# Vector-shift tail of the output path: GpSimd order of root, close and finish around the Laplacian steps, and ScalarE seeding of the rotating PSUM accumulators

A Trainium2 kernel in raw Bass, reviewed for correctness before it was run.

## The reference

~~~python
import numpy as np
import jax
import jax.numpy as jnp
def _softmax(x, axis=-1):
    return jax.nn.softmax(x, axis=axis)
def _gelu(x):
    return jax.nn.gelu(x, approximate=True)
def _silu(x):
    return jax.nn.silu(x)
def _sigmoid(x):
    return jax.nn.sigmoid(x)
def _layernorm(x, axis=-1, eps=1e-05):
    m = jnp.mean(x, axis=axis, keepdims=True)
    v = jnp.var(x, axis=axis, keepdims=True)
    return (x - m) / jnp.sqrt(v + eps)
def _scatter_add(tgt, idx, src, axis=0):
    return tgt.at[idx].add(src)
def _segment_sum(src, seg, n):
    return jax.ops.segment_sum(src, seg, n)
kernel_name = 'mk_cond_resid_d4_seqx_r2_d25dea'
def setup_inputs(seed: int=0):
    np.random.seed(seed)
    _w = jnp.asarray
    def _rec_inputs():
        import jax
        import jax.numpy as jnp
        _rk = jax.random.key(seed)
        x = 0.5 + 0.2887 * jax.random.normal(jax.random.fold_in(_rk, 1), (8, 1024, 512), jnp.float32)
        _lenS = 1024 - jax.random.randint(jax.random.fold_in(_rk, 7), (8,), 0, max(1, 1024 // 4) + 1, jnp.int32)
        _lenS2 = 1024 - jax.random.randint(jax.random.fold_in(_rk, 8), (8,), 0, max(1, 1024 // 4) + 1, jnp.int32)
        condB_zX = jax.random.uniform(jax.random.fold_in(_rk, 11), (8,), jnp.float32, 0.0, 0.983423)
        condB_zY = jax.random.uniform(jax.random.fold_in(_rk, 12), (8,), jnp.float32, 0.0, 0.979075)
        condB_zR = jax.random.uniform(jax.random.fold_in(_rk, 13), (8,), jnp.float32, 0.0, 0.9968)
        itok_B_0_2 = jax.random.randint(jax.random.fold_in(_rk, 14), (8,), 0, 3, jnp.int32)
        itok_B_0_7 = jax.random.randint(jax.random.fold_in(_rk, 15), (8,), 0, 8, jnp.int32)
        itok_B_0_6 = jax.random.randint(jax.random.fold_in(_rk, 16), (8,), 0, 7, jnp.int32)
        return (x, condB_zX, condB_zY, condB_zR, itok_B_0_2, itok_B_0_7, itok_B_0_6)
    x, condB_zX, condB_zY, condB_zR, itok_B_0_2, itok_B_0_7, itok_B_0_6 = _rec_inputs()
    def _L0_cond_setup():
        import jax, jax.numpy as jnp
        import numpy as np
        key = jax.random.key(seed)
        k1, k2, k3, k4 = jax.random.split(key, 4)
        B, H, W = (64, 512, 512)
        return {'y': jax.random.uniform(k1, (B, H, W), dtype=jnp.float32), 'zX': jax.random.uniform(k2, (B, 1), dtype=jnp.float32), 'zY': jax.random.uniform(k3, (B, 1), dtype=jnp.float32), 'zR': jax.random.uniform(k4, (B, 1), dtype=jnp.float32), 'dx': 1, 'dy': 1}
    _L0_cond_all = _L0_cond_setup()
    _L0_cond_in = {k: v for k, v in _L0_cond_all.items() if k in ()}
    del _L0_cond_all
    def _L1_cond_setup():
        import jax, jax.numpy as jnp
        import numpy as np
        NEG_INF = -1e+30
        key = jax.random.key(seed)
        k1, k2, k3, k4, k5 = jax.random.split(key, 5)
        B, S, D, A = (16, 512, 512, 128)
        hidden = jax.random.normal(k1, (B, S, D), dtype=jnp.float32)
        W1 = jax.random.normal(k2, (D, A), dtype=jnp.float32) / np.sqrt(D)
        b1 = jax.random.normal(k3, (A,), dtype=jnp.float32) * 0.01
        v = jax.random.normal(k4, (A,), dtype=jnp.float32) / np.sqrt(A)
        prompt_type_ids = jax.random.randint(k5, (B,), 0, 3, dtype=jnp.int32)
        return {'hidden': hidden, 'W1': W1, 'b1': b1, 'v': v, 'prompt_type_ids': prompt_type_ids}
    _L1_cond_all = _L1_cond_setup()
    _L1_cond_in = {k: v for k, v in _L1_cond_all.items() if k in ('W1', 'b1', 'v')}
    del _L1_cond_all
    def _L2_cond_setup():
        import jax, jax.numpy as jnp
        import numpy as np
        S, O, H = (8, 512, 512)
        B, N = (32, 256)
        key = jax.random.key(seed)
        k1, k2, k3, k4 = jax.random.split(key, 4)
        x = jax.random.normal(k1, (B, N, H), dtype=jnp.float32)
        subject_id = jax.random.randint(k2, (B,), 0, S)
        wbound = jnp.sqrt(2.0 / 6.0) * jnp.sqrt(3.0 / H)
        weight = jax.random.uniform(k3, (S, O, H), minval=-wbound, maxval=wbound, dtype=jnp.float32)
        bbound = 1.0 / jnp.sqrt(H)
        bias = jax.random.uniform(k4, (S, O), minval=-bbound, maxval=bbound, dtype=jnp.float32)
        return {'x': x, 'subject_id': subject_id, 'weight': weight, 'bias': bias}
    _L2_cond_all = _L2_cond_setup()
    _L2_cond_in = {k: v for k, v in _L2_cond_all.items() if k in ('weight', 'bias')}
    del _L2_cond_all
    def _L3_cond_setup():
        import jax, jax.numpy as jnp
        import numpy as np
        N_PROFILES = 8
        HIDDEN = 512
        BOTTLENECK = 128
        EPS = 1e-05
        key = jax.random.key(seed)
        ks = jax.random.split(key, 8)
        B, S, H, K, P = (16, 1024, HIDDEN, BOTTLENECK, N_PROFILES)
        down_w = jax.random.normal(ks[0], (P, H, K), dtype=jnp.float32) * (1.0 / np.sqrt(H))
        down_b = jax.random.normal(ks[1], (P, K), dtype=jnp.float32) * 0.01
        up_w = jax.random.normal(ks[2], (P, K, H), dtype=jnp.float32) * (1.0 / np.sqrt(K))
        up_b = jax.random.normal(ks[3], (P, H), dtype=jnp.float32) * 0.01
        ln_g = jnp.ones((P, H), dtype=jnp.float32)
        ln_b = jnp.zeros((P, H), dtype=jnp.float32)
        hidden = jax.random.normal(ks[4], (B, S, H), dtype=jnp.float32)
        profile_ids = jax.random.randint(ks[5], (B,), 0, P)
        return {'hidden': hidden, 'profile_ids': profile_ids, 'down_w': down_w, 'down_b': down_b, 'up_w': up_w, 'up_b': up_b, 'ln_g': ln_g, 'ln_b': ln_b}
    _L3_cond_all = _L3_cond_setup()
    _L3_cond_in = {k: v for k, v in _L3_cond_all.items() if k in ('down_w', 'down_b', 'up_w', 'up_b', 'ln_g', 'ln_b')}
    del _L3_cond_all
    return {'x': x, 'condB_zX': condB_zX, 'condB_zY': condB_zY, 'condB_zR': condB_zR, 'itok_B_0_2': itok_B_0_2, 'itok_B_0_7': itok_B_0_7, 'itok_B_0_6': itok_B_0_6, 'L1_cond_W1': _L1_cond_in['W1'], 'L1_cond_b1': _L1_cond_in['b1'], 'L1_cond_v': _L1_cond_in['v'], 'L2_cond_weight': _L2_cond_in['weight'], 'L2_cond_bias': _L2_cond_in['bias'], 'L3_cond_down_w': _L3_cond_in['down_w'], 'L3_cond_down_b': _L3_cond_in['down_b'], 'L3_cond_up_w': _L3_cond_in['up_w'], 'L3_cond_up_b': _L3_cond_in['up_b'], 'L3_cond_ln_g': _L3_cond_in['ln_g'], 'L3_cond_ln_b': _L3_cond_in['ln_b']}
def reference(x, condB_zX, condB_zY, condB_zR, itok_B_0_2, itok_B_0_7, itok_B_0_6, L1_cond_W1, L1_cond_b1, L1_cond_v, L2_cond_weight, L2_cond_bias, L3_cond_down_w, L3_cond_down_b, L3_cond_up_w, L3_cond_up_b, L3_cond_ln_g, L3_cond_ln_b):
    import jax
    import jax.numpy as jnp
    def _L0_cond_ref(y, zX, zY, zR, dx, dy):
        import jax, jax.numpy as jnp
        import numpy as np
        yp_x = jnp.pad(y, ((0, 0), (0, 0), (1, 1)), mode='reflect')
        lap_x = (yp_x[:, :, :-2] - 2.0 * y + yp_x[:, :, 2:]) / (dx * dx)
        yp_y = jnp.pad(y, ((0, 0), (1, 1), (0, 0)), mode='reflect')
        lap_y = (yp_y[:, :-2, :] - 2.0 * y + yp_y[:, 2:, :]) / (dy * dy)
        du_dt = zX[:, :, None] * lap_x + zY[:, :, None] * lap_y + zR[:, :, None] * y * (1.0 - y)
        return du_dt
    def _L1_cond_ref(hidden, W1, b1, v, prompt_type_ids):
        import jax, jax.numpy as jnp
        import numpy as np
        NEG_INF = -1e+30
        B, S, D = hidden.shape
        attn_in = jnp.tanh(jnp.einsum('bsd,da->bsa', hidden, W1) + b1)
        scores = jnp.einsum('bsa,a->bs', attn_in, v)
        idx = jnp.arange(S)
        j = idx[:, None]
        l = idx[None, :]
        prefix_m = l <= j
        postfix_m = l >= j
        cloze_m = l != j
        pt = prompt_type_ids[:, None, None]
        mask = jnp.where(pt == 0, prefix_m[None], jnp.where(pt == 1, postfix_m[None], cloze_m[None]))
        masked_scores = jnp.where(mask, scores[:, None, :], NEG_INF)
        p = jax.nn.softmax(masked_scores, axis=-1)
        cnt = jnp.sum(mask, axis=-1).astype(hidden.dtype)
        pooled = jnp.einsum('bjl,bld->bjd', p, hidden) / cnt[..., None]
        return pooled
    def _L2_cond_ref(x, subject_id, weight, bias):
        import jax, jax.numpy as jnp
        import numpy as np
        S, O, H = (8, 512, 512)
        B, N = (32, 256)
        W = weight[subject_id]
        b = bias[subject_id]
        y = jnp.einsum('bnh,boh->bno', x, W) + b[:, None, :]
        return y
    def _L3_cond_ref(hidden, profile_ids, down_w, down_b, up_w, up_b, ln_g, ln_b):
        import jax, jax.numpy as jnp
        import numpy as np
        N_PROFILES = 8
        HIDDEN = 512
        BOTTLENECK = 128
        EPS = 1e-05
        Wd = down_w[profile_ids]
        bd = down_b[profile_ids][:, None]
        Wu = up_w[profile_ids]
        bu = up_b[profile_ids][:, None]
        g = ln_g[profile_ids][:, None]
        b = ln_b[profile_ids][:, None]
        z = jax.nn.relu(jnp.einsum('bsh,bhk->bsk', hidden, Wd) + bd)
        y = hidden + jnp.einsum('bsk,bkh->bsh', z, Wu) + bu
        mu = jnp.mean(y, axis=-1, keepdims=True)
        var = jnp.mean(jnp.square(y - mu), axis=-1, keepdims=True)
        return (y - mu) * jax.lax.rsqrt(var + EPS) * g + b
    x = x + _L0_cond_ref(x, condB_zX[:, None], condB_zY[:, None], condB_zR[:, None], 1, 1)
    x = x + _L1_cond_ref(x, L1_cond_W1, L1_cond_b1, L1_cond_v, itok_B_0_2)
    x = x + _L2_cond_ref(x, itok_B_0_7, L2_cond_weight, L2_cond_bias)
    x = x + _L3_cond_ref(x, itok_B_0_6, L3_cond_down_w, L3_cond_down_b, L3_cond_up_w, L3_cond_up_b, L3_cond_ln_g, L3_cond_ln_b)
    return x
_drawn_inputs = setup_inputs
def setup_inputs(seed=0):
    import zlib
    import numpy as np
    out = dict(_drawn_inputs(seed))
    spreads = {'L3_cond_ln_g': (1.0, 0.2), 'L3_cond_ln_b': (0.0, 0.1)}
    factors = {'L1_cond_W1': 8.0,
     'L1_cond_b1': 8.0,
     'L1_cond_v': 8.0,
     'L3_cond_down_b': 8.0,
     'L3_cond_up_b': 7.821}
    for name, (base, spread) in spreads.items():
        noise = np.random.default_rng([zlib.crc32(name.encode()), seed]).standard_normal(out[name].shape)
        drawn = base * np.exp(spread * noise) if base else spread * noise
        out[name] = jnp.asarray(drawn.astype(out[name].dtype))
    for name, factor in factors.items():
        out[name] = (out[name] * factor).astype(out[name].dtype)
    return out
~~~

## The kernel before

This version failed with a data race:

~~~text
RaceCondition: Single-core race (core 0)
WRITE(y0) without proper synchronization with prior op READ(y0) which is Activation instruction #72, but this WRITE is only synchronized with Activation instructions through #68.
Prior Instruction I-4975 : ACT Activation wait:S[delta_ps]>=1 out=[dt.float32@delta_set:[[512, 128], [1, 512]]] in=[dt.float32@y0_set:[[512, 128], [1, 512]], 0, 1, 0] func=ActivationFunctionType.Identity  update:S[delta_kept]++1
Current Instruction I-4978 : ACT Activation wait:S[y_free]>=9 out=[dt.float32@y0_set:[[512, 128], [1, 512]]] in=[dt.float32@bias_all_set:[[512, 128], [1, 512]], 0, 1, 0] func=ActivationFunctionType.Identity  update:S[y_seeded]++1
~~~

Parts that the change does not touch are left out, as marked.

~~~python
from contextlib import ExitStack
import numpy as np
import concourse.bass as bass
from concourse import mybir
F32 = mybir.dt.float32
F32R = mybir.dt.float32r
I32 = mybir.dt.int32
ALU = mybir.AluOpType
ACT = mybir.ActivationFunctionType
AX = mybir.AxisListType
P = 128
BIG = -1.0e30
EPS = 1e-5
TABLE = 7
Z_X, Z_Y, CENTRE, MINUS_R, IS_PREFIX, IS_POSTFIX, IS_CLOZE = range(7)
def wait_past(eng, sem, count):
    if isinstance(count, int) and count <= 0:
        return
    eng.wait_ge(sem, count)
class Chain:
    def __init__(self, sem, per_batch):
        self.sem, self.per_batch, self.n = sem, per_batch, 0
# ... lines 23 to 30 left out
def build(nc, x, condB_zX, condB_zY, condB_zR, itok_B_0_2, itok_B_0_7, itok_B_0_6,
          L1_W1, L1_b1, L1_v, L2_w, L2_b, L3_dw, L3_db, L3_uw, L3_ub, L3_g, L3_b, out):
    B, S, D = x.shape
    A = L1_W1.shape[1]
    NJ = S // P
    KD = D // P
    NC = NJ // 2
    NSUB, NPROF = L2_w.shape[0], L3_dw.shape[0]
    assert A == P and NJ == 8 and KD == 4
    HALF = S // 2
    NB = NJ * NJ
    MASK = P + NB + NJ
    YB, XB, OB = 3, 2, 4
    with ExitStack() as ctx:
        def sb(name, shape, dt=F32):
            return ctx.enter_context(nc.sbuf_tensor(name, shape, dt))
        def ps(name, cols):
            return ctx.enter_context(nc.psum_tensor(name, [P, cols], F32))
        def sem(name):
            return ctx.enter_context(nc.semaphore(name))
# ... lines 51 to 61 left out
        table = sb("table", [P, TABLE, B])
        xn = sb("xn", [P, NC, 2, D + 2])
        xu = sb("xu", [P, NC, 2, D])
        xd = sb("xd", [P, 2, 2, D])
        cur = sb("cur", [P, TABLE])
# ... lines 67 to 76 left out
        for q in range(2):
            with nc.sbuf_tensor(f"x1t{q}", [P, KD, S], F32) as a:
                x1t.append(a)
            x2l.append(sb(f"x2l{q}", [P, KD, S], F32R))
            with nc.sbuf_tensor(f"x1{q}", [P, KD, NJ, P], F32) as a:
# ... lines 82 to 116 left out
        NF = 5
        front_ps = ctx.enter_context(nc.psum_tensor("front_ps", [P, NF, 512], F32))
# ... lines 119 to 123 left out
        W_PARTS = ((0, 1), (2,), (3,))
        w_ps = (pair_b, cbank, cbank)
        SN, ZG = cbank[:, 0:NJ], cbank[:, NJ:2 * NJ]
        BZ = pair_a[:, 512:513]
        GROUPS = ((0, 3), (3, 6), (6, 8))
        GROUP_BANK = ((0, 1, 2), (3, 4, 2))
        GROUP_ORDER = (2, 0, 1)
        NG = len(GROUPS)
# ... lines 132 to 135 left out
        MI = cols(NJ)
        MDIAG, MCAR, M, NEGM = cols(NJ), cols(NJ), cols(NJ), cols(NJ)
        KM = cols(NB)
        ARG = cols(2 * NJ + NB)
        EX = cols(2 * NJ + NB)
        E_ROW, KAP, ALH = EX[:, 0:NJ], EX[:, NJ:NJ + NB], EX[:, NJ + NB:]
        ZD, CC, ZT, RZ, AL = cols(NJ), cols((KD + 1) * NJ), cols(NJ), cols(NJ), cols(NJ)
# ... lines 143 to 160 left out
        scaled_rows = sem("scaled_rows")
        around = sem("around")
        own_done = sem("own_done")
        l0_done = sem("l0_done")
# ... lines 165 to 208 left out
        delta_ps = sem("delta_ps")
        delta_kept = sem("delta_kept")
        shifted = sem("shifted")
        y_seeded = sem("y_seeded")
# ... lines 213 to 225 left out
        pool_own = sem("pool_own")
        x_loaded = [sem(f"x_loaded{c}") for c in range(NC)]
        below_added = [sem(f"below_added{c}") for c in range(NC)]
        base_stored = [sem(f"base_stored{i}") for i in range(XB)]
        stored = [sem(f"stored{i}") for i in range(OB)]
        CREDIT = NJ
        LAST, FIRST_LAST = B - 1, 2
        SEEDED = (1, 3, 4, 5, 6, 7)
        CONST_DMAS, SCALAR_DMAS, CONST_MADE = 3, 4, 3
        X_DMAS = [5] + [2] * (NC - 1)
        BELOW_DMAS = [1] * (NC - 1) + [4]
# ... lines 237 to 251 left out
        def _(sp):
# ... lines 253 to 273 left out
            def load_x(n, c):
                r0, size = c * 2 * P, 2 * P
                wait_past(sp, l0_done, NC * (n - 1) + c + 1)
                def get(dst, lo, hi):
                    src = x[bass.ds(n, 1), lo:hi, :]
# ... lines 279 to 294 left out
            def load_rows(n):
# ... lines 296 to 298 left out
                sp.wait_ge(table_made, 1)
                shift_first = (L3_ub, L3_b) if n == LAST else (L3_b, L3_ub)
                for i, (a, token_value) in enumerate(((shift_first[0], profile), (shift_first[1], profile),
                                                      (L2_b, subject))):
# ... lines 303 to 326 left out
            def load(n, q):
                load_rows(n)
                load_linear(n)
                load_scale(n, q)
                for c in range(NC):
                    load_x(n + 1, c)
            load_scalars()
# ... lines 334 to 342 left out
            load_scale(0, 0)
            for c in range(NC):
                sp.wait_ge(rows_summed, 2 * c + 2)
                load_x(1, c)
# ... lines 347 to 352 left out
        def _(pool):
# ... lines 354 to 389 left out
            def add_below(m, c):
                r0, size = c * 2 * P, 2 * P
                pool.wait_ge(x_loaded[c], 16 * X_DMAS[c] * m + 16)
                def add(dst, lo, hi):
# ... lines 394 to 396 left out
                    else:
                        src = src.rearrange("b p d -> p (b d)")
                    pool.dma_start(dst, src, accum_op=ALU.add).then_inc(below_added[c], 16)
                if c == NC - 1:
                    add(xu[:, c, 0, :], r0 + 1, r0 + 1 + P)
                    add(xu[0:112, c, 1, :], r0 + P + 1, r0 + P + 113)
                    add(xu[112:P - 1, c, 1, :], r0 + P + 113, S)
                    add(xu[P - 1:P, c, 1, :], S - 2, S - 1)
                else:
                    add(xu[:, c, :, :], r0 + 1, r0 + 1 + size)
            def left_and_right(m, c):
                pool.wait_ge(halo, NC * m + c + 1)
                wait_past(pool, l0_done, NC * m + c - 1)
                pool.tensor_tensor(xd[:, c % 2, :, :], xn[:, c, :, 0:D], xn[:, c, :, 2:D + 2],
                                   ALU.add).then_inc(pool_a, 1)
            def first_left_and_right(c):
                pool.wait_ge(halo, c + 1)
                wait_past(pool, scaled_rows, c - 1)
                pool.tensor_tensor(xd[:, c % 2, :, :], xn[:, c, :, 0:D], xn[:, c, :, 2:D + 2],
                                   ALU.add).then_inc(pool_a, 1)
            def bias_rest(n, q):
                pool.wait_ge(wul_ready, n + 1)
                pool.wait_ge(bias_h, n + 1)
                rest = bias[P // 2:P, q, :]
                pool.tensor_tensor(rest, rows[P // 2:P, :], rest.bitcast(F32),
                                   ALU.subtract).then_inc(bias_ready, 1)
                pool.wait_ge(bias_ready, n + 1)
            def root(b, t):
                r = t % OB
                pool.wait_ge(ve_ready, NJ * b + t + 1)
                pool.tensor_tensor(rstd[:, r:r + 1], ve[:, r:r + 1], minus_half[:, :],
                                   ALU.pow).then_inc(rstd_ready, 1)
            def close(b, t):
                o = o_sb[:, t % OB, :]
                pool.wait_ge(scaled, NJ * b + t + 1)
                pool.wait_ge(delta_kept, b + 1)
                pool.tensor_tensor(o, o, delta[:, :], ALU.add).then_inc(shifted, 1)
            def finish(b, t):
                pool.wait_ge(scaled if b == LAST else shifted, NJ * b + t + 1)
                pool.wait_ge(base_stored[t % XB], 16 * (NJ // XB * b + t // XB) + 32)
                pool.dma_start(out[bass.ds(b, 1), blk(t), :].rearrange("b p d -> p (b d)"),
                               o_sb[:, t % OB, :], accum_op=ALU.add).then_inc(stored[t % OB], 16)
            def left_and_right_behind(m, c):
                pool.wait_ge(around, NC * (m - 1) + c)
                left_and_right(m, c)
            def rest_up(n, q):
                pool.wait_ge(wuh_ready, n + 1)
                pool.tensor_tensor(wul[:, q, :], wu[:, :], wuh[:, q, :].bitcast(F32),
                                   ALU.subtract).then_inc(wul_ready, 1)
            def rest_x2(n, q, k):
                assert k < KD - 1
                pool.wait_ge(x2h_ready, KD * n + k + 1)
                pool.wait_ge(x2s, NG * (KD * n + k + 1))
                pool.tensor_tensor(x2l[q][:, k, :], x2f[:, k % 2, :], x2h[q][:, k, :].bitcast(F32),
                                   ALU.subtract).then_inc(x2l_ready, 1)
            def program(b, n, m, q):
                if n is None and m is None:
                    root(b, 1)
                    finish(b, 0)
                    root(b, 2)
                    finish(b, 1)
                    for t in range(3, NJ):
                        root(b, t)
                    return
                if n is None and b is None:
                    for c in range(NC):
                        first_left_and_right(c)
                    constants()
                    pool.wait_ge(rows_summed, NJ)
                    open_slots()
                    rest_up(m, 1 - q)
                    bias_rest(m, 1 - q)
                    return
                if b is not None:
                    root(b, 1)
                if m is not None:
                    add_below(m, 0)
                    add_below(m, 1)
                    add_below(m, 2)
                    add_below(m, 3)
                if b is not None:
                    finish(b, 0)
                    close(b, 1)
                    root(b, 2)
                if m is not None:
                    left_and_right(m, 0)
                if b is not None:
                    finish(b, 1)
                    root(b, 3)
                    close(b, 2)
                if m is not None:
                    left_and_right_behind(m, 1)
                if n is not None:
                    rest_x2(n, q, 0)
                if b is not None:
                    finish(b, 2)
                    close(b, 3)
                    root(b, 4)
                if n is not None:
                    rest_x2(n, q, 1)
                if b is not None:
                    finish(b, 3)
                    close(b, 4)
                if n is not None:
                    rest_x2(n, q, 2)
                if b is not None:
                    finish(b, 4)
                    root(b, 5)
                if m is not None:
                    left_and_right(m, 2)
                    pool.wait_ge(around, NC * (m - 1) + 2)
                if b is not None:
                    close(b, 5)
                    root(b, 6)
                    finish(b, 5)
                if m is not None:
                    left_and_right(m, 3)
                if b is not None:
                    root(b, 7)
                if m is not None:
                    pool.wait_ge(l0_done, NC * m + NC)
                if b is not None:
                    close(b, 6)
                    finish(b, 6)
                    close(b, 7)
                    finish(b, 7)
                if n is not None:
                    root(n, 0)
                if m is not None:
                    rest_up(m, 1 - q)
                    bias_rest(m, 1 - q)
                if n is not None and n != LAST:
                    close(n, 0)
            def open_slots():
                for slot in range(OB):
                    pool.dma_start(o_sb[0:1, slot, :], L3_g[0:1, :]).then_inc(stored[slot], 16)
            diagonals()
            run(pool, program)
        @block.tensor
        def _(pe):
            mm = pe.matmul
            def split_product(dst, parts, first, last):
                for q, (lhs, rhs) in enumerate(parts):
                    ins = mm(dst, lhs, rhs, start=first and q == 0, stop=last and q == len(parts) - 1,
                             skip_group_check=True)
                return ins
            def transpose_x1(n, q, c):
                pe.wait_ge(l0_done, NC * n + c + 1)
                wait_past(pe, *((wtl_ready, 3 * n - 2), (zf_ready, 4 * n), (x1t_ready, NC * n + 1),
                                (x1t_ready, NC * n + 2))[c])
                pair = (pair_b, pair_a)[c % 2]
                for k in range(KD):
                    for j in range(2):
                        ins = pe.transpose(pair[:, k * 2 * P + j * P:k * 2 * P + (j + 1) * P],
                                           x1[q][:, k, 2 * c + j, :], ident[:, :])
                ins.then_inc(xt_ps, 1)
            def sum_rows(t):
                pe.wait_ge(x_loaded[t // 2], 16)
                if t >= 4:
                    pe.wait_ge(rows_taken, (1, 2, 3, 5)[t - 4])
                mm(row_ps[t], beside, xn[:, t // 2, t % 2, 1:D + 1], start=True, stop=False, skip_group_check=True)
                if t == 0:
                    pe.wait_ge(ends_made, 1)
                    pe.wait_ge(edges_in, 64)
                mm(row_ps[t], ends[:, t, :], edges, start=False, stop=True, skip_group_check=True
                   ).then_inc(rows_summed, 1)
            def score_hidden(n, q, h):
                pe.wait_ge(x1t_ready, NC * n + 2 * h + 2)
                if h == 0:
                    wait_past(pe, x2s, KD * NG * n)
                    wait_past(pe, wtl_ready, 3 * n)
                for k in range(KD):
                    ins = mm(hidden_ps[h], w1[:, k, :], x1t[q][:, k, half(h)],
                             start=k == 0, stop=k == KD - 1)
                ins.then_inc(h_ps, 1)
            def spread_scores(n, h):
                pe.wait_ge(th_ready, 2 * n + h + 1)
                pe.wait_ge(x1t_ready, NC * n + 3)
                mm(pair_b[:, half(h)], v_col[:, 0:1].to_broadcast([P, P]), th[:, half(h)], start=True, stop=True
                   ).then_inc(sc_ps, 1)
            def scores_by_row(n):
                pe.wait_ge(th_ready, 2 * n + 2)
                for j in range(NJ):
                    ins = mm(SN[:, j:j + 1], th[:, blk(j)], v_col[:, :], start=True, stop=True)
                ins.then_inc(sn_ps, 1)
            def down_through_w(n):
                pe.wait_ge(wn_ready, n + 1)
                pe.wait_ge(th_ready, 2 * n + 2)
                for hb in range(KD):
                    for ob in range(KD):
                        ins = mm(pair_a[:, blk(hb)], wn[:, ob, blk(hb)], wd[:, ob, :],
                                 start=ob == 0, stop=ob == KD - 1)
                ins.then_inc(v_ps, 1)
                for ob in range(KD):
                    ins = mm(BZ, wd[:, ob, :], b_col[:, ob:ob + 1], start=ob == 0, stop=ob == KD - 1)
                ins.then_inc(bz_ps, 1)
            def block_sums(n):
                pe.wait_ge(ex_ready, n + 1)
                mm(ZG, ones[:, :], E_ROW, start=True, stop=True).then_inc(g_ps, 1)
            def transpose_w(n, part):
                if part == 0:
                    pe.wait_ge(x2s, KD * NG * (n + 1))
                for hb in W_PARTS[part]:
                    if hb == 3:
                        pe.wait_ge(wtl_ready, 3 * n + 2)
                    for ob in range(KD):
                        ins = pe.transpose(w_ps[part][:, (hb - W_PARTS[part][0]) * D + ob * P:
                                                      (hb - W_PARTS[part][0]) * D + (ob + 1) * P],
                                           wn[:, ob, blk(hb)], ident[:, :])
                ins.then_inc(wt_ps, 1)
            def transpose_p(n, h):
                pe.wait_ge(pn_ready, 2 * n + h + 1)
                pe.wait_ge(vl_ready, n + 1)
                pe.wait_ge(bz_ready, n + 1)
                for j in range(4 * h, 4 * h + 4):
                    ins = pe.transpose(pair_a[:, blk(j)], pn[:, blk(j)], ident[:, :])
                ins.then_inc(pt_ps, 1)
            def transpose_alpha(n):
                pe.wait_ge(al_ready, n + 1)
                pe.wait_ge(sb_read, 2 * n + 2)
                for j in range(NJ):
                    ins = pe.transpose(pair_b[:, blk(j)], AL[:, j:j + 1].to_broadcast([P, P]), ident[:, :])
                ins.then_inc(al_ps, 1)
            def pool_blocks(n, q, k, groups):
                for g in groups:
                    j0, j1 = GROUPS[g]
                    last = [NG * u + GROUP_ORDER.index(v) for u in range(k) for v in range(NG)
                            if GROUP_BANK[u % 2][v] == GROUP_BANK[k % 2][g]]
                    if last:
                        pe.wait_ge(x2s, KD * NG * n + max(last) + 1)
                    elif k == 0 and g < 2:
                        pe.wait_ge(pt_ready, 2 * n + g + 1)
                    else:
# ... lines 630 to 648 left out
            def linear(b, q, t):
# ... lines 650 to 659 left out
                for k in range(KD):
                    if t == 0 and k != 1:
                        pe.wait_ge(wtl_ready, 3 * b + (1, 1, 2, 3)[k])
                    ins = split_product(y[:, :], (
# ... lines 664 to 674 left out
            def adapter_up(b, q, t):
# ... lines 676 to 679 left out
                if t % (NJ // 2) == 0:
                    pe.wait_ge(zl_ready, 2 * b + t // (NJ // 2) + 1)
                if b == LAST:
                    mm(y[:, :], rows_on[:, 1, :], bias[:, q, :], start=False, stop=False, skip_group_check=True)
                ins = split_product(y[:, :], (
# ... lines 685 to 687 left out
            def program(b, n, m, q):
                if n is None and m is None:
                    adapter_up(b, 1 - q, 3)
                    linear(b, 1 - q, 4)
# ... lines 692 to 698 left out
                    return
                if n is None and b is None:
                    pe.wait_ge(dve_setup, 1)
                    for _ in range(3):
# ... lines 703 to 777 left out
                if m is not None:
                    score_hidden(m, 1 - q, 1)
                    spread_scores(m, 0)
                if n is not None and n != LAST:
                    spread_delta(n, q)
                if m is not None:
                    spread_scores(m, 1)
                    scores_by_row(m)
                    down_through_w(m)
                    block_sums(m)
                if n is not None:
                    linear(n, q, 2)
                    linear(n, q, 3)
                    adapter_up(n, q, 2)
                if m is not None:
                    transpose_p(m, 0)
            run(pe, program)
        @block.scalar
        def _(act):
            def copy(dst, src):
                return act.activation(dst, src, ACT.Identity)
            def reflect(m, c):
                act.wait_ge(x_loaded[c], 16 * X_DMAS[c] * m + 16)
                copy(xn[:, c, :, 0:D + 2:D + 1], xn[:, c, :, 2:D:D - 3]).then_inc(halo, 1)
            def scale_rows(m, c):
                act.wait_ge(cur_ready, m + 1)
                act.wait_ge(below_added[c], 16 * BELOW_DMAS[c] * m)
                act.activation(xu[:, c, :, :], xu[:, c, :, :], ACT.Identity,
                               scale=cur[:, Z_Y:Z_Y + 1]).then_inc(scaled_rows, 1)
            def scale_sides(c):
                act.wait_ge(pool_a, c + 1)
                act.activation(xu[:, c, :, :], xd[:, c % 2, :, :], ACT.Identity,
                               scale=cur[:, Z_X:Z_X + 1]).then_inc(scaled_rows, 1)
            def first_centre(c):
                act.wait_ge(cur_ready, 1)
                wait_past(act, l0_done, c - 1)
                act.activation(own0[:, c % 2, :, :], xn[:, c, :, 1:D + 1], ACT.Identity,
                               bias=cur[:, CENTRE:CENTRE + 1], scale=cur[:, MINUS_R:MINUS_R + 1]
                               ).then_inc(c_done, 1)
            def centre(m, c):
                act.wait_ge(around, NC * (m - 1) + c + 1)
                act.activation(xd[:, c % 2, :, :], xn[:, c, :, 1:D + 1], ACT.Identity,
                               bias=cur[:, CENTRE:CENTRE + 1], scale=cur[:, MINUS_R:MINUS_R + 1]
                               ).then_inc(c_done, 1)
            def keep_x1t(n, q, c):
                act.wait_ge(xt_ps, NC * n + c + 1)
                wait_past(act, y_ps, NJ * (n - 2) + 2 * c + 2)
                pair = (pair_b, pair_a)[c % 2]
                copy(x1t[q][:, :, c * 2 * P:(c + 1) * 2 * P],
                     pair[:, :].rearrange("p (k q) -> p k q", k=KD)).then_inc(x1t_ready, 1)
            def hidden(n, h):
                wait_past(act, p_mm, KD * n)
                act.wait_ge(h_ps, 2 * n + h + 1)
                act.activation(th[:, half(h)], hidden_ps[h], ACT.Tanh,
                               bias=b1_col[:, 0:1]).then_inc(th_ready, 1)
            def small_exps(n):
                act.wait_ge(arg_ready, n + 1)
                wait_past(act, g_ps, n)
                act.activation(EX, ARG, ACT.Exp).then_inc(ex_ready, 1)
            def row_exps(n):
                act.wait_ge(negm_ready, n + 1)
                for j in range(NJ):
                    ins = act.activation(pn[:, blk(j)], pn[:, blk(j)], ACT.Exp, bias=NEGM[:, j:j + 1],
                                         accum_out=ZD[:, j:j + 1])
                ins.then_inc(p_exp, 1)
            def round_v(n):
                act.wait_ge(v_ps, n + 1)
                wait_past(act, z_ps, 2 * n)
                copy(vh[:, :, :], pair_a[:, 0:KD * P].rearrange("p (k q) -> p k q", k=KD)
                     ).then_inc(vh_ready, 1)
            def round_w(n, part):
                lo, hi = W_PARTS[part][0], W_PARTS[part][-1] + 1
                act.wait_ge(wt_ps, 3 * n + part + 1)
                wait_past(act, y_ps, NJ * n)
                copy(wth[:, lo:hi, :], w_ps[part].rearrange("p (k q) -> p k q", k=hi - lo)
                     ).then_inc(wth_ready, 1)
            def round_up(n, q):
                act.wait_ge(up_loaded, 16 * n + 16)
                wait_past(act, y_free, NJ * (n - 1) + CREDIT)
                copy(wuh[:, q, :], wu[:, :]).then_inc(wuh_ready, 1)
            def round_bias(n, q):
                act.wait_ge(row_loaded, 96 * n + 96)
                wait_past(act, y_free, NJ * (n - 1) + CREDIT)
                copy(bias[:, q, :], rows[:, :]).then_inc(bias_h, 1)
            def keep_p(n, h):
                act.wait_ge(pt_ps, 2 * n + h + 1)
                if h == 0:
                    copy(pt[:, :, P], E_ROW)
                copy(pt[:, 4 * h:4 * h + 4, 0:P], pair_a[:, half(h)].rearrange("p (j l) -> p j l", l=P)
                     ).then_inc(pt_ready, 1)
            def keep_alpha(n):
                act.wait_ge(al_ps, n + 1)
                wait_past(act, x2s, KD * NG * n)
                copy(alb[:, :], pair_b[:, :]).then_inc(alb_ready, 1)
            def round_x2(n, q, k):
                act.wait_ge(x2s, NG * (KD * n + k + 1))
                copy(x2h[q][:, k, :], x2f[:, k % 2, :]).then_inc(x2h_ready, 1)
            def adapter_relu(n, h):
                act.wait_ge(bz_ready, n + 1)
                act.wait_ge(z_ps, 2 * n + h + 1)
                wait_past(act, u_ps, NJ * n - NJ // 2 + h * (NJ // 2))
                act.activation(zf[:, half(h)], pair_a[:, half(h)], ACT.Relu,
                               bias=bz[:, 0:1]).then_inc(zf_ready, 1)
                act.activation(zh[:, half(h)], pair_a[:, half(h)], ACT.Relu,
                               bias=bz[:, 0:1]).then_inc(zf_ready, 1)
            def keep_bias(n):
                act.wait_ge(bias_ps, n + 1)
                copy(bias_all[:, :], ys[2][:, :]).then_inc(bias_kept, 1)
            def keep_delta(n):
                act.wait_ge(delta_ps, n + 1)
                wait_past(act, shifted, NJ * n)
                copy(delta[:, :], ys[0][:, :]).then_inc(delta_kept, 1)
            def seed(b, t):
                act.wait_ge(bias_kept, b + 1)
                act.wait_ge(y_free, NJ * b + before(t, YB) + 1 + CREDIT)
                copy(ys[t % YB][:, :], bias_all[:, :]).then_inc(y_seeded, 1)
            def keep_x3(b, t):
                act.wait_ge(y_ps, NJ * b + t + 1)
                act.wait_ge(base_stored[t % XB], 16 * (NJ // XB * b + t // XB) + 16)
                copy(x3[:, t % XB, :], ys[t % YB][:, :]).then_inc(x3_ready, 1)
            def scale(b, t):
                o = o_sb[:, t % OB, :]
                act.wait_ge(rstd_ready, NJ * b + t + 1)
                act.wait_ge(y_free, NJ * b + t + 1 + CREDIT)
                act.activation(o, o, ACT.Identity, scale=rstd[:, t % OB:t % OB + 1]).then_inc(scaled, 1)
            def store_base(b, t):
                act.wait_ge(x3_ready, NJ * b + t + 1)
                act.dma_start(out[bass.ds(b, 1), blk(t), :].rearrange("b p d -> p (b d)"),
                              x3[:, t % XB, :]).then_inc(base_stored[t % XB], 16)
            def keep_last_x3(t):
                act.wait_ge(y_ps, NJ * LAST + t + 1)
                if t - XB >= FIRST_LAST:
                    act.wait_ge(last_sum, t - XB - FIRST_LAST + 1)
                else:
                    act.wait_ge(base_stored[t % XB], 16 * (NJ // XB * LAST + t // XB) + 16)
                copy(x3[:, t % XB, :], ys[t % YB][:, :]).then_inc(x3_ready, 1)
            def store_last(t):
                act.wait_ge(last_sum, t - FIRST_LAST + 1)
                act.dma_start(out[LAST:LAST + 1, blk(t), :].rearrange("b p d -> p (b d)"),
                              o_sb[:, t % OB, :]).then_inc(last_stored[t % OB], 16)
            def program(b, n, m, q):
                if n is None and m is None:
                    keep_last_x3(2)
                    seed(b, 4)
                    keep_last_x3(3)
                    scale(b, 1)
                    seed(b, 5)
                    keep_last_x3(4)
                    seed(b, 6)
                    store_last(2)
                    keep_last_x3(5)
                    seed(b, 7)
                    store_last(3)
                    for t in range(6, NJ):
                        keep_last_x3(t)
                        store_last(t - 2)
                    store_last(NJ - 2)
                    store_last(NJ - 1)
                    return
                if n is None and b is None:
                    reflect(m, 0)
                    first_centre(0)
                    reflect(m, 1)
                    scale_sides(0)
                    first_centre(1)
                    reflect(m, 2)
                    scale_sides(1)
                    reflect(m, 3)
                    first_centre(2)
                    scale_sides(2)
                    keep_x1t(m, 1 - q, 0)
                    scale_sides(3)
                    first_centre(3)
                    keep_x1t(m, 1 - q, 1)
                    keep_x1t(m, 1 - q, 2)
                    hidden(m, 0)
                    keep_x1t(m, 1 - q, 3)
                    round_up(m, 1 - q)
                    hidden(m, 1)
                    round_bias(m, 1 - q)
                    return
                if n is not None:
                    small_exps(n)
                    row_exps(n)
                    round_v(n)
                if b is not None:
                    keep_x3(b, 2)
                    store_base(b, 2)
                    keep_x3(b, 3)
                    store_base(b, 3)
                    seed(b, 4)
                    scale(b, 1)
                if m is not None:
                    reflect(m, 0)
                    reflect(m, 1)
                    reflect(m, 2)
                    reflect(m, 3)
                if n is not None:
                    keep_p(n, 0)
                    keep_p(n, 1)
                    keep_alpha(n)
                if m is not None:
                    scale_rows(m, 0)
                    centre(m, 0)
                if b is not None:
                    keep_x3(b, 4)
                    store_base(b, 4)
                    seed(b, 5)
                if n is not None:
                    round_x2(n, q, 0)
                if b is not None:
                    scale(b, 2)
                if n is not None:
                    round_x2(n, q, 1)
                if m is not None:
                    scale_rows(m, 1)
                if b is not None:
                    seed(b, 6)
                    scale(b, 3)
                    keep_x3(b, 5)
                    store_base(b, 5)
                if n is not None:
                    round_x2(n, q, 2)
                if b is not None:
                    seed(b, 7)
                    scale(b, 4)
# ... lines 1004 to 1049 left out
                if n is not None:
                    scale(n, 0)
                    if n != LAST:
                        keep_delta(n)
                    seed(n, 3)
# ... lines 1055 to 1062 left out
        def _(dve):
# ... lines 1064 to 1100 left out
            def take_scalars(n):
                opening.start()
                wait_past(dve, c_done, NC * n)
                dve.tensor_copy(cur[:, :], table[:, :, bass.ds(n, 1)].rearrange("p a b -> p (a b)")
                                ).then_inc(cur_ready, 1)
# ... lines 1106 to 1114 left out
            def add_around(m, c):
                dve.wait_ge(scaled_rows, NC * m + c + 1)
                dve.wait_ge(pool_a, NC * m + c + 1)
                dve.scalar_tensor_tensor(out=xu[:, c, :, :], in0=xd[:, c % 2, :, :], scalar=cur[:, Z_X:Z_X + 1],
                                         in1=xu[:, c, :, :], op0=ALU.mult, op1=ALU.add
                                         ).then_inc(around, 1)
            def add_rows(c):
                dve.wait_ge(scaled_rows, c + 1)
# ... lines 1123 to 1139 left out
            def times_x(m, c):
                dve.wait_ge(c_done, NC * m + c + 1)
                dve.tensor_tensor(xd[:, c % 2, :, :], xd[:, c % 2, :, :], xn[:, c, :, 1:D + 1],
                                  ALU.mult).then_inc(own_done, 1)
            def diffuse(m, q, c):
                dve.wait_ge(own_done, NC * m + c + 1)
                wait_past(dve, y_ps, NJ * (m - 2) + 2 * c + 2)
                dve.tensor_tensor(x1[q][:, :, 2 * c:2 * c + 2, :].rearrange("p k j i -> p j k i"),
# ... lines 1148 to 1264 left out
            def moments(b, t):
# ... lines 1266 to 1273 left out
                dve.wait_ge(mv_ready, NJ * b + t + 1)
                if isinstance(b, int) and b == LAST and t - OB >= FIRST_LAST:
                    dve.wait_ge(last_stored[t % OB], 16)
                else:
# ... lines 1278 to 1284 left out
            def sum_last(t):
                dve.wait_ge(rstd_ready, NJ * LAST + t + 1)
                dve.wait_ge(x3_ready, NJ * LAST + t + 1)
                dve.wait_ge(y_free, NJ * LAST + t + 1 + CREDIT)
                o = o_sb[:, t % OB, :]
                dve.scalar_tensor_tensor(out=o, in0=o, scalar=rstd[:, t % OB:t % OB + 1], in1=x3[:, t % XB, :],
                                         op0=ALU.mult, op1=ALU.add).then_inc(last_sum, 1)
            def program(b, n, m, q):
                if n is None and m is None:
                    moments(b, 1)
                    subtract_mean(b, 1 - q, 1)
# ... lines 1296 to 1299 left out
                    return
                if n is None and b is None:
                    take_scalars(m)
                    for c in range(NC):
                        first_times_x(c)
                        add_rows(c)
# ... lines 1306 to 1420 left out
_INS = ["x", "condB_zX", "condB_zY", "condB_zR", "itok_B_0_2", "itok_B_0_7", "itok_B_0_6",
        "L1_cond_W1", "L1_cond_b1", "L1_cond_v", "L2_cond_weight", "L2_cond_bias", "L3_cond_down_w",
        "L3_cond_down_b", "L3_cond_up_w", "L3_cond_up_b", "L3_cond_ln_g", "L3_cond_ln_b"]
def kernel(**inputs):
# ... lines 1425 to 1428 left out
    for name in _INS:
        a = np.ascontiguousarray(inputs[name])
        arrays[f"in_{name}"] = a
        args.append(nc.dram_tensor(f"in_{name}", a.shape, mybir.dt.from_np(a.dtype),
                                   kind="ExternalInput").ap())
    out = nc.dram_tensor("out_0", inputs["x"].shape, F32, kind="ExternalOutput").ap()
# ... lines 1435 to 1437 left out
~~~

## The change

The previous version stopped on a race over `y0`: ScalarE reads the spread shift vector out of that bank in `keep_delta` and then writes the seed of row block 3 into it. The seed of block 3 now waits for `delta_kept` on every batch that has a shift. On GpSimd, the `root` calls for blocks 6 and 7 and the last `left_and_right` move ahead of the shift-and-store work of blocks 5 to 7. That work now runs as one group after `l0_done` of batch m, which also replaces the separate wait on `around`.

~~~diff
--- before.py
+++ after.py
@@ -503,20 +503,19 @@
                     finish(b, 4)
                     root(b, 5)
                 if m is not None:
                     left_and_right(m, 2)
-                    pool.wait_ge(around, NC * (m - 1) + 2)
+                if b is not None:
+                    root(b, 6)
+                if m is not None:
+                    left_and_right(m, 3)
+                if b is not None:
+                    root(b, 7)
+                if m is not None:
+                    pool.wait_ge(l0_done, NC * m + NC)
                 if b is not None:
                     close(b, 5)
-                    root(b, 6)
                     finish(b, 5)
-                if m is not None:
-                    left_and_right(m, 3)
-                if b is not None:
-                    root(b, 7)
-                if m is not None:
-                    pool.wait_ge(l0_done, NC * m + NC)
-                if b is not None:
                     close(b, 6)
                     finish(b, 6)
                     close(b, 7)
                     finish(b, 7)
@@ -889,8 +888,10 @@
                 copy(delta[:, :], ys[0][:, :]).then_inc(delta_kept, 1)
             def seed(b, t):
                 act.wait_ge(bias_kept, b + 1)
                 act.wait_ge(y_free, NJ * b + before(t, YB) + 1 + CREDIT)
+                if t == 3 and b != LAST:
+                    act.wait_ge(delta_kept, b + 1)
                 copy(ys[t % YB][:, :], bias_all[:, :]).then_inc(y_seeded, 1)
             def keep_x3(b, t):
                 act.wait_ge(y_ps, NJ * b + t + 1)
                 act.wait_ge(base_stored[t % XB], 16 * (NJ // XB * b + t // XB) + 16)
~~~

## The check

The check is the build for the chip, then a run in the instruction-level simulator with its race detector on. The run must end, and the outputs must be finite and agree with the reference within bounds. The ways it can end:

A. it passes
B. a data race: two accesses to the same memory (SBUF, PSUM or DRAM) that nothing orders, a PSUM bank conflict among them
C. a semaphore race: a wait that different increments can meet, or an increment or clear that is not ordered with a wait and can change what the wait sees
D. deadlock or hang: instructions wait on each other for ever, whether the build finds the cycle, the simulator stops, or the run times out
E. NaN or inf turns up in an output or on the way
F. wrong values: finite, but they differ from the reference by more than the check allows
G. a read of memory that was never written or still holds another tile's data, or an access out of bounds
H. the build refuses the kernel: no space, an operand or instruction that the hardware rules do not allow, or a check of the builder such as low-precision accumulation
I. the chip stops the program with an error

## The review, before the run

**The reported race on `y0`.** PE writes `ys[0]` in `spread_delta`, ACT reads it in `keep_delta`, and ACT overwrites it in `seed(n, 3)`. The old seed waited on `bias_kept` and `y_free`; `y_free` covers block 0's earlier use of the bank, but neither covers ACT's own later read. The new `act.wait_ge(delta_kept, b + 1)` targets the increment attached to that read. Batch n performs increment n+1 of `delta_kept`, and `keep_delta(n)` is issued just before `seed(n, 3)`. ACT therefore waits on an earlier instruction of its own, and no cycle forms. PE's write of the shift is ordered by `act.wait_ge(delta_ps, n + 1)`.

**Last batch.** `keep_delta` is skipped there, and the new guard `b != LAST` matches the guard at its call. The count never reaches B and nothing waits for B. `close` is not called for LAST, and `finish` uses `scaled` there.

**`delta` buffer.** `keep_delta(n)` waits `shifted >= 8n`, so all eight closes of batch n-1 have read it. Each close waits `delta_kept >= b+1`. The close order is still 0 (at the end of the earlier trip), then 1 to 7, so the `shifted` thresholds keep their meaning.

**Moved GpSimd work, deadlock.** `root` 6, `left_and_right(m, 3)`, `root` 7 and the `l0_done` wait keep their relative order. Only `close(b, 5)` and `finish(b, 5)` move behind them, so the question is who needs those two early.
- `shifted` is read only by `finish` and by `keep_delta(n)`. The latter already needed close 7, which was already behind the `l0_done` wait.
- `stored[1]` from `finish(b, 5)` gates the next use of output slot 1, which is `moments(n, 1)`. That belongs to the next trip: the drain program starts with `moments(b, 1)`.
- `root(b, 6)` and `root(b, 7)` need moments whose slots were released by `finish(b, 2)` and `finish(b, 3)`, both issued earlier.
- `l0_done` of m needs `y_ps` up to `8*(m-2)+8`, which is the linear stage of batch b. That does not depend on close 5.

**`rstd` slots.** `root(b, 6)` overwrites column 2 and `root(b, 7)` column 3. GpSimd has already passed `close(b, 2)` and `close(b, 3)`, which waited for the `scaled` counts of their last readers. `root(n, 0)` follows `close(b, 4)`, and the next batch's `root` 1 follows `close(b, 5)`.

**Removed `around` wait.** `left_and_right(m, 3)` writes `xd[1]`. Its own wait is `l0_done >= 4m+2`, meaning `diffuse(m, 1)` is done, and that is later than `add_around(m, 1)`. `left_and_right(m, 2)` likewise waits `l0_done >= 4m+1`. The removed wait protected no data beyond these.

**`o_sb` and DRAM.** Each `finish` still waits its own `shifted` count and the base store. For t=5 that is `16*(4b+2)+32`, matching the opening credit and three stores on that semaphore. The finishes now issued close together use separate slots, separate `stored` semaphores and separate output rows.

**Edge trips.** With b None, GpSimd runs `left_and_right` 2 and 3 and then the `l0_done` wait. With m None, it runs roots 6 and 7 and then closes 5 to 7. Both are satisfiable.

**PSUM contents and numerics.** PE's block 3 product waits for the seed, and the bank's written-bits are already set by PE matmuls, so accumulation onto the seed holds. The arithmetic is unchanged. The row swap for LAST is consistent with putting `L3_ub` into the seed and adding `L3_b - L3_ub` later, or the reverse on LAST. No tile, shape or dtype changes.

**Least trusted place.** The steady state with b, n and m all present deserves the least trust. The earlier run stopped in batch 0, so `keep_delta`'s wait on the previous batch's closes has not been seen to run. The ACT and DVE middle sections are also left out. The `scaled` counts imply that `scale(b, 7)` precedes `scale(n, 0)`, which precedes `keep_delta(n)`, so the visible chain closes.

Chances: A 0.77, B 0.10, C 0.02, D 0.05, E 0.005, F 0.035, G 0.01, H 0.005, I 0.005.

Forecast: A.

## The result

The version passed the check.

## Why

**The bank `y0`.** The failing run named two ScalarE instructions. The earlier one waits `delta_ps>=1`, which is `keep_delta(0)` reading `ys[0]`. The later one waits `y_free>=9`. With `NJ * b + before(t, YB) + 1 + CREDIT` and CREDIT 8, that is batch 0 with `before` equal to 0, so it is the seed of block 3 writing `ys[0]`. The `y_free` count did not cover ScalarE's own later read, and the race detector did not accept program order on one engine as synchronization.

The new `act.wait_ge(delta_kept, b + 1)` waits for the increment attached to exactly that read. `bias_kept` already does this for `keep_bias`, which reads `ys[2]`.

**No hang from that wait.** Batches 0 to 6 call `keep_delta`, so `delta_kept` ends at 7. The seed's guard `b != LAST` matches the call's `n != LAST`.
- Without the guard, batch 7 would wait for 8 and stop for ever (not run).
- With `b` in place of `b + 1`, batch 0 would wait for nothing and the reported race would remain (not run).

On PE, `spread_delta(n, q)` stands before `linear(n, q, 3)`. The chain from spread to keep, seed and product therefore runs forward only.

**`xd[1]` after the `around` wait was removed.** `left_and_right(m, 3)` waits `l0_done >= 4m+2`, the completion of chunk 1 of m.
- `diffuse(m, 1)` waits `own_done` from `times_x(m, 1)`.
- `times_x(m, 1)` waits `c_done` from `centre(m, 1)`.
- `centre(m, 1)` waits `around >= 4(m-1)+2`, which is the removed threshold itself.

The removed wait was thus implied for the later GpSimd write of `xd[1]` in this trip. A weaker `l0_done` bound in `left_and_right` would have let GpSimd overwrite `xd[1]` under its readers (not run).

**Moved closes and finishes.** `keep_delta(n)` waits `shifted >= 8n`, so it needs `close(b, 7)`. That close stood behind the same `l0_done` wait before the change, so moving close 5 there adds no new kind of dependence.

`root(b, 6)` and `root(b, 7)` reuse `rstd` columns 2 and 3. `close(b, 2)` and `close(b, 3)` come earlier on GpSimd and waited on `scaled`, the readers' count. Output slots 2 and 3 are released by `finish(b, 2)` and `finish(b, 3)`, also issued earlier. Moving `finish(b, 3)` behind `root(b, 7)` would put the slot's release behind a wait that appears to need it (not run).

**Accumulating stores.** `finish(b, 5)` waits `base_stored[1]` at `16*(4b+2)+32`. That equals one opening credit plus 4b+3 base stores, so the accumulate follows the base store of its own rows. The move left this wait unchanged.

**What is not settled.** No run shows the seed's wait without the GpSimd reorder, so it is open whether the reorder was needed or only changed timing. The increment of `l0_done`, VectorE's wait on `stored` and `scale(b, 5)` to `scale(b, 7)` stand in lines left out. For those the passing run is the evidence.

## On a chip

The pass does not show that results on a chip stay within the bounds: the Trainium skill's page "ScalarE: Activation LUTs" says that `Exp` and `Tanh` are table-driven piecewise cubics and not fp32-exact, and nothing shown says how the simulator computes them. The order of the `y0` read and write rests on a completion semaphore in the code, so it does not depend on simulator timing.

## The review in hindsight

The forecast was right. The deciding step was matching the new wait to the increment attached to the raced read ("batch n performs increment n+1") and checking that the LAST guard is the same at the call and at the wait. Asking who needs close 5 and finish 5 early then covered the second half of the change.

Two places were thinner than they read. The removed `around` wait was closed with "that is later than `add_around(m, 1)`", without the links through `own_done`, `c_done` and `centre`. The links are in the code and the conclusion holds.

The sentence on the row swap for LAST ("or the reverse on LAST") left two readings open. The diff does not touch that path, but the earlier run stopped on a race in batch 0, so it had not confirmed the last batch's values. Only the passing run does.

## What to carry to other kernels

When one engine reads a PSUM bank and later overwrites it, check for a wait or an explicit drain that covers the completion of that read, directly or through other engines; here a count covering the bank's previous use was not enough for the race detector, even on one engine. When such a wait is added, count the increments over all batches and give the wait the same condition as the increment. When a wait is removed in a reorder, follow the semaphores of the wait before each access it guarded back until they reach the removed threshold, and check that no moved release has ended up behind a wait that needs it.
